# A change to a kernel

A Trainium2 kernel in raw Bass for eight cores. Each change is traced through the code before it is run; then its result is given, and at the end why.

## The inputs

From the reference program:

~~~python
kernel_name = 'mk_seq_preln_d1_jaxref_1024_17a599'
~~~

The reference program's inputs, by name, type and shape, before any split over the cores:

~~~text
L0_attn_x: float32 [8, 2048, 1024]
L0_attn_W_in: float32 [4096, 1024]
L0_attn_A_log: float32 [2048, 16]
L0_attn_W_B: float32 [16, 2048]
L0_attn_W_C: float32 [16, 2048]
L0_attn_W_dt: float32 [2048, 2048]
L0_attn_b_dt: float32 [2048]
L0_attn_D: float32 [2048]
L0_attn_output_gate: float32 [1]
L0_attn_W_out: float32 [1024, 2048]
L0_ffn_w_gate: float32 [4096, 1024]
L0_ffn_w_up: float32 [4096, 1024]
L0_ffn_w_down: float32 [1024, 4096]
~~~

## The kernel

This version passes the check below. Parts that the changes do not touch are left out, as marked.

~~~python
import contextlib
import numpy as np
import concourse.bass as bass
import concourse.mybir as mybir
from concourse.bass_utils import run_bass_kernel_spmd
F32 = mybir.dt.float32
F16 = mybir.dt.float16
BF16 = mybir.dt.bfloat16
FP8 = mybir.dt.float8e4
ALU = mybir.AluOpType
ACTF = mybir.ActivationFunctionType
AXX = mybir.AxisListType.X
L, D, E, N, II = 2048, 1024, 2048, 16, 4096
CH, NCH = 512, 4
EC, DC = E // 128, D // 128
SL = EC * N
END = NCH * SL
BEGIN, STOP = -80, END + 170
EPS = 1e-5
MAGIC = 12582912.0
MAGIC16 = 1536.0
CAP = 30.0
RA, RH, RC = 6, 6, 6
RF, RI = 5, 3
def spread(start, width, items):
    return [(start + i * width // len(items), it) for i, it in enumerate(items)]
def o_parts(p):
    return [(("o", p, h, d), s) for h in range(2) for d in range(2) for s in range(4)]
def gu_parts(p, halves):
    out = []
    for pairs in halves:
        for ic in range(8):
            for h in pairs:
                for kind in "gu":
                    out += [((kind, p, ic, 2 * h + i), 0) for i in range(2)]
    return out
def d_parts(p, h):
    return [(("d", p, h, d), s) for d in range(2) for s in range(8)]
def xz_parts(ch):
    return ([(("x", ch, c), 0) for c in range(EC)]
            + [(("z", ch, c), 0) for c in range(EC)])
def dt_parts(ch, c):
    return [(("dt", ch, c), s) for s in range(2)]
def stage_parts(ch):
# ... lines 45 to 55 left out
    for c in range(EC):
        ahead = ch * EC + c + 2
        items = dt_parts(ahead // EC, ahead % EC) if ahead < NCH * EC else []
        if ch == 0 and c % 2 == 1:
            items += [(("z", 0, j), 0) for j in (c, c + 1) if j < EC]
        rest = ffn[:nf[c]]
        ffn = ffn[nf[c]:]
        more = xz[:nx[c]]
        xz = xz[nx[c]:]
        if c == 13 and ch + 1 < NCH:
            more = more + [(("bc", ch + 1), s) for s in range(2)]
        if c == 14 and ch + 1 < NCH:
            more = more + [(("bt", ch + 1), 0)]
        out += spread(t0 + c * N, N, items + more + rest)
    return out
def first_parts():
    out = [(-50 + 2 * c, (("x", 0, c), 0)) for c in range(EC)]
    out += [(-18, (("bc", 0), 0)), (-17, (("bc", 0), 1)), (-15, (("bt", 0), 0))]
    for c in range(2):
        out += [(-13 + 2 * c + s, q) for s, q in enumerate(dt_parts(0, c))]
    return out + [(-8, (("z", 0, 0), 0))]
def last_parts():
    p = NCH - 1
    out = [(END + 8 + i + i // 8 * 6, q) for i, q in enumerate(o_parts(p))]
    out += [(END + 36 + i, q) for i, q in enumerate(gu_parts(p, [(0,), (1,)]))]
    out += [(END + 114 + i, q) for i, q in enumerate(d_parts(p, 0))]
    out += [(END + 136 + i, q) for i, q in enumerate(d_parts(p, 1))]
    return out
PARTS = first_parts()
# ... lines 85 to 90 left out
FIRST, FINAL = {}, {}
# ... lines 92 to 94 left out
PARTNER = {}
# ... lines 96 to 98 left out
while _i < len(_zg):
    a, b = _zg[_i], _zg[_i + 1] if _i + 1 < len(_zg) else None
    if b is not None and a[0] == b[0] and _at[b] - _at[a] <= 4:
        PARTNER[b] = a
        _i += 1
    _i += 1
BANKS = 3
BANK, BEFORE = {}, {}
EVICT = {}
SILU = {}
_free = [(-10**6, None)] * BANKS
_timed, _now = [], -10**6
for _t, (_key, _s) in PARTS:
    _t = _now = max(_t, _now)
    if _s == FIRST[_key]:
        _n = 2 if _key[0] in "od" else 1
        _order = sorted(range(BANKS), key=lambda b: _free[b][0])[:_n]
        _t = _now = max(_t, *(_free[b][0] + 1 for b in _order))
        BANK[_key] = _order
        BEFORE[_key] = [_free[b][1] for b in _order]
# ... lines 119 to 131 left out
PARTS = _timed
ORD = {part: i + 1 for i, (_, part) in enumerate(PARTS)}
SLOT = {part: t for t, part in PARTS}
def ends(key):
    return SLOT[key, FINAL[key]]
def part_value(key):
    return ORD[key, FINAL[key]]
AT = {e: {} for e in ("pe", "act", "dve", "pool", "sp")}
def put(engine, t, *what):
    AT[engine].setdefault(t, []).append(what)
for _t, (_key, _s) in PARTS:
    put("pe", _t, _key, _s)
ACT_ORD, DVE_ORD = {}, {}
# ... lines 145 to 150 left out
ZNUM = {k: n for n, k in enumerate(q[0] for _, q in PARTS if q[0][0] == "z")}
for _key in FINAL:
# ... lines 153 to 160 left out
    elif _key[0] == "bt":
        for q in range(4):
            _c0 = (_key[1] - 1) * SL + 15 * N if _key[1] else -12
            put("dve", max(_c0 + 4 * q + 4, _t + 1), "diag", _key[1], q)
            put("sp", max(_c0 + 4 * q + 5, _t + 1), "cload", _key[1], q)
    elif _key[0] == "u":
        put("dve", _t + 1, "peak", _key)
# ... lines 168 to 182 left out
for _p in range(NCH):
    _t1 = EVICT["u", _p, 7, 1][1]
    _t2 = EVICT["u", _p, 7, 3][1]
    for _h, _t in ((0, _t1), (1, max(_t2, _t1 + 4))):
        put("dve", _t + 2, "qscale", _p, _h)
        for i in range(2):
# ... lines 189 to 192 left out
XT = []
# ... lines 194 to 199 left out
for _p in range(NCH):
# ... lines 201 to 204 left out
    for _h in range(2):
        _d1 = EVICT["d", _p, 0, 1][1]
        _t = EVICT["u", _p, 7, 3][1] + 4 if _h == 0 else _d1 + 3
        if _p == 0:
            _t = max(_t, SL + 11 * N + 11)
        XT += [("d", 4 * _p + 2 * _h + i, _t + i, 0) for i in range(2)]
XUSE = {(k, tg): i for i, (k, tg, _, _) in enumerate(XT)}
for _k, _tg, _t, _t2 in XT:
    put("sp", _t, "xload", _k, _tg)
    if _k == "n":
        put("dve", _t2, "stat", "n", _tg)
        put("act", _t2 + 1, "rstd", "n", _tg)
        put("dve", _t2 + 1, "ln1", _tg)
        put("sp", _t2 + 2, "xnstore", _tg)
put("sp", BEGIN + 12, "xnturn", 0)
put("sp", -40, "xnturn", 1)
put("sp", 14 * N + 8, "xnturn", 2)
put("sp", SL + 14 * N + 8, "xnturn", 3)
PREP = []
for _i, (_pass, _m, _j) in enumerate([(a, m, j) for a in ("abs", "tern") for m in range(2)
                                      for j in range(32)]):
    PREP.append((_pass, _m, _j, 2 * _i))
for _i, (_pass, _m, _j) in enumerate([(a, 2, j) for a in ("abs", "tern")
                                      for j in range(32)]):
    PREP.append((_pass, _m, _j, SL + 5 * N + 2 + (_i * 96) // 64 + (6 if _i >= 32 else 0)))
NP0 = 128
for _i, (_pass, _m, _j, _t) in enumerate(PREP):
    put("sp", _t - (4 if _i < NP0 else 2), "pload", _i)
    put("act", _t, _pass, _i)
    if _pass == "abs" and _j == 31:
        put("dve", _t + 1 if _m == 2 else _t, "psum", _m)
    if _pass == "tern":
        put("dve", _t + 1, "tern", _i)
        put("sp", _t + 2, "pstore", _i)
NB = sorted([(t2, "n", tg) for k, tg, _, t2 in XT if k == "n"]
            + [(t, w[0], 4 * w[1] + w[2]) for t, ws in AT["dve"].items() for w in ws
               if w[0] == "ln2"])
NBUSE = {(k, i): n for n, (_, k, i) in enumerate(NB)}
NB_TERN = sum(t < PREP[NP0 + 32][3] for t, _, _ in NB)
assert all(t < PREP[NP0 + 32][3] or t > PREP[-1][3] + 2 for t, _, _ in NB)
LN = {w[1:]: n for n, w in enumerate(
    w for t in sorted(AT["dve"]) for w in AT["dve"][t] if w[0] == "stat")}
for _p in range(NCH):
    for _g in range(4):
        _t = (_p + 1) * SL + (6 if _g == 3 else _g + (3 if _p == 0 else -6))
        put("sp", _t, "yload", _p, _g)
for _k in range(NCH * EC):
    put("dve", _k * N + N + 3, "yev", _k)
    put("pool", _k * N + N + 3, "gate", _k)
    put("sp", _k * N + N + 4, "ystore", _k)
    put("sp", _k * N + N - 2, "zload", _k)
CASTS = ([("x", i) for i in range(4)] + [("dt", 0), ("z", 0), ("dt", 1), ("dt", 2),
         ("z", 1), ("dt", 3), ("dt", 4), ("z", 2), ("dt", 5), ("z", 3), ("dt", 6),
         ("dt", 7), ("o", 0), ("o", 1)])
CAST = {c: i for i, c in enumerate(CASTS)}
for _i in range(len(CASTS)):
    put("pool", BEGIN + _i if _i < 8 else 4 + 6 * (_i - 8), "cast", _i)
def tile_of(key, s):
    kind = key[0]
    if kind == "dt":
        return "F", ("wdt", key[1], key[2])
    if kind == "o":
        return "F", ("wo", key[1], key[2], key[3], s)
    if kind in "gu":
        h = key[3] // 2 if key[1] == NCH - 1 else 0
        return "F", ("w" + kind, key[1], h, key[2])
    if kind == "d":
        return "F", ("wd", key[1], key[2], key[3], s // 2)
    if kind in "xz":
        return "I", ("w" + kind, key[1], key[2])
    return None, None
RING = {"F": [], "I": []}
WIDX, NEED, DONE = {}, {}, {}
for _t, (_key, _s) in PARTS:
    _r, _w = tile_of(_key, _s)
    if _r:
        if _w not in WIDX:
            WIDX[_w] = len(RING[_r])
            RING[_r].append(_w)
            NEED[_w] = _t
        DONE[_w] = (_t, ORD[_key, _s])
for _r, _size, _lead in (("F", RF, 24), ("I", RI, 20)):
    for _i, _w in enumerate(RING[_r]):
        _t = max(NEED[_w] - _lead, BEGIN + 14)
        if _w[0:2] == ("wd", 0):
            _t = max(_t, PREP[-1][3] + 3)
        if _i >= _size:
            _t = max(_t, DONE[RING[_r][_i - _size]][0] + 1)
        assert _t < NEED[_w], (_w, _t, NEED[_w])
        put("sp", _t, "wload", _r, _i)
for _eng, _table in (("act", ACT_ORD), ("dve", DVE_ORD)):
    _n = 0
    for _t in sorted(AT[_eng]):
        for _w in AT[_eng][_t]:
            if _w[0] == "evict":
                _n += 2 if _w[1][0] in "od" else 1
                _table[_w[1]] = _n
def exp_value(tau):
    t = tau // 2 * 2 - 4
    return tau + 1 + min(max(t // 2, 0), (END - SL) // 2)
def u_value(j):
    return j + 1 + max(0, j - 2)
def y_value(q):
    return q + 1 + min(q + 3, END // 2)
def build_program():
    nc = bass.Bass("TRN2", target_bir_lowering=False)
    def given(name, shape):
        return nc.dram_tensor(name, shape, F32, kind="ExternalInput").ap()
    x_in = given("x", [L, D])
    w_in = given("w_in", [32 * 128, 1024])
    w_dt = given("w_dt", [16 * 128, 2048])
    w_out = given("w_out", [8 * 128, 2048])
    w_ffn = [given("w_g", [1024, 4096]), given("w_u", [1024, 4096]),
             given("w_d", [1024, 4096])]
    w_bc = given("w_bc", [128, EC * 32])
    a_log = given("a_log", [128, SL])
    b_dt = given("b_dt", [128, EC])
    d_vec = given("d_vec", [128, EC])
    gate = given("gate", [1])
    out = nc.dram_tensor("out", [L, D], F32, kind="ExternalOutput").ap()
    def kept(name, shape, dtype):
        return nc.dram_tensor(name, shape, dtype).ap()
    win_s = kept("win_s", [32 * 128, 1024], BF16)
    wdt_s = kept("wdt_s", [16 * 128, 2048], BF16)
    wout_s = kept("wout_s", [8 * 128, 2048], BF16)
    wq_s = [kept(f"wq{i}_s", [1024, 4096], FP8) for i in range(3)]
    xn_s = kept("xn_s", [NCH, DC, CH, 128], BF16)
    iq_s = kept("iq_s", [2 * NCH, DC, 256, 128], BF16)
    q2_s = kept("q2_s", [2 * NCH, 32, 256, 128], BF16)
    w_s = kept("w_s", [NCH * EC, 4, 128, 128], BF16)
    sz_s = kept("sz_s", [NCH * EC, 128, CH], BF16)
    yb_s = kept("yb_s", [NCH, EC, 128, CH], BF16)
    bc_s = kept("bc_s", [NCH, 32, CH], BF16)
    x1_s = kept("x1_s", [L, D], F32)
    base = contextlib.ExitStack()
    def keep(name, shape, dtype, **k):
        return base.enter_context(nc.sbuf_tensor(name, shape, dtype, **k))
    def region(rows):
        with contextlib.ExitStack() as es:
            return [es.enter_context(nc.sbuf_tensor(n, s, d, is_transpose_dest=t))
                    for n, s, d, t in rows]
    xnF = keep("xnF", [128, DC * CH], BF16, is_transpose_dest=True)
    xqF = keep("xqF", [128, DC * CH], BF16, is_transpose_dest=True)
    wT = [keep(f"wT{i}", [128, CH], BF16, is_transpose_dest=True) for i in range(3)]
    xs = keep("xs", [128, 2 * EC * CH], BF16)
    dtb = keep("dtb", [128, 3 * CH], BF16)
    wv = keep("wv", [128, CH], BF16)
    szb = keep("szb", [128, 2 * CH], BF16)
    szev = keep("szev", [128, 2 * CH], BF16)
    a_t = keep("a_t", [128, RA * CH], F32)
    H_t = keep("H_t", [128, RH * CH], F32)
    hc = keep("hc", [128, RC * CH], BF16)
    diag = keep("diag", [128, 4 * N * 128], BF16)
    Cb = keep("Cb", [128, N * CH], BF16)
    ysum = keep("ysum", [128, CH], F32)
    yb = keep("yb", [128, 2 * CH], BF16)
    xt = keep("xt", [128, 2 * D], F32)
    xc = keep("xc", [128, D], F32)
    nb = keep("nb", [128, 2 * D], BF16)
    wF = keep("wF", [128, RF * 2048], BF16)
    wI = keep("wI", [128, RI * 1024], BF16)
    spt = keep("spt", [128, CH], F32)
    A_all = keep("A_all", [128, SL], F32)
    h_state = keep("h_state", [128, SL], F32)
    wbc = keep("wbc", [128, EC * 32], BF16)
    BCsb = keep("BCsb", [32, CH], BF16)
    BT = keep("BT", [128, 4 * N], BF16)
    ident = keep("ident", [128, 128], BF16)
    ones = keep("ones", [128, 128], F32)
    D_all = keep("D_all", [128, EC], F32)
    bdt = keep("bdt", [128, EC], F32)
    bcap = keep("bcap", [128, EC], F32)
    cst = keep("cst", [128, 4], F32)
    cols = keep("cols", [128, 8], F32)
    gcol = keep("gcol", [128, 2], F32)
    acc = keep("acc", [128, 96], F32)
    asum = keep("asum", [128, 1], F32)
    st = keep("st", [128, 16], F32)
    lnc = keep("lnc", [128, 4], F32)
    sgam = keep("sgam", [128, 16], F32)
    suam = keep("suam", [128, 16], F32)
    beta = keep("beta", [128, 16], F32)
    qsc = keep("qsc", [128, 16], F32)
    pk = keep("pk", [128, 32], F32)
    pkm = keep("pkm", [128, 4], F32)
    (gu,) = region([("gu", [128, 4 * II], BF16, False)])
    (q2F,) = region([("q2F", [128, 4 * II], BF16, True)])
    (ybr,) = region([("ybr", [128, EC * CH], BF16, False)])
    pf0, p16a, p8a = region([("pf0", [128, 4 * 1024], F32, False),
                             ("p16a", [128, 2 * 1024], BF16, False),
                             ("p8a", [128, 4 * 1024], FP8, False)])
    u_ps = base.enter_context(nc.psum_tensor("u_ps", [128, 2048], F32))
    y_ps = base.enter_context(nc.psum_tensor("y_ps", [128, CH], F32))
    ps = [base.enter_context(nc.psum_tensor(f"ps{i}", [128, CH], F32))
          for i in range(BANKS)]
    sem = nc.alloc_semaphore
    def sems(name, n):
        return [sem(f"{name}{i}") for i in range(n)]
    s_con, s_aexp, s_ident, s_ready = (sem(n) for n in ("con", "aexp", "ident", "ready"))
    s_cast = sems("cast", len(CASTS))
    s_wbc = sem("wbc_in")
    s_scan, s_exp, s_hc, s_uy = (sem(n) for n in ("scan", "exp", "hc", "uy"))
    s_part, s_actev, s_dveev = sem("part"), sem("actev"), sem("dveev")
    s_soft, s_w, s_wst, s_wt = sem("soft"), sem("wmul"), sem("wst"), sems("wt", 3)
# ... lines 409 to 423 left out
    def blk(t, i, w=CH):
        return t[:, i * w:(i + 1) * w]
    def u_tile(tau):
        pair = u_ps[:, tau // 2 % 2 * 1024:tau // 2 % 2 * 1024 + 1024]
        return pair.rearrange("p (t n) -> p t n", n=2)[:, :, tau % 2]
    def slots(engine):
        for t in range(BEGIN, STOP):
            yield t, AT[engine].get(t, [])
    def pbuf(i):
        return blk(pf0, i % 4, 1024) if i < NP0 else blk(xt, (i - NP0) % 2, D)
    def p16buf(i):
        if i < NP0:
            return blk(p16a, i % 2, 1024)
        return blk(nb, i % 2, D)
    def p8buf(i):
        if i < NP0:
            return blk(p8a, i % 4, 1024)
        return xc[:, :].bitcast(FP8)[:, i % 4 * 1024:i % 4 * 1024 + 1024]
    def sync_program(sp):
# ... lines 443 to 447 left out
        def x_free(i):
            if i < 2:
                return
            kind, tg = XT[i - 2][0:2]
            if kind == "n":
                sp.wait_ge(s_ln1, tg + 1)
            elif kind == "o":
                sp.wait_ge(s_x1st[i % 2], 16 * (tg // 2 + 1))
                sp.wait_ge(s_ln2, tg + 1)
            else:
                sp.wait_ge(s_outst[i % 2], 16 * (tg // 2 + 1))
        def x_load(kind, tg):
            i = XUSE[kind, tg]
            x_free(i)
            rows = slice(tg * 128, tg * 128 + 128)
            if kind == "d":
                sp.wait_ge(s_x1st[i % 2], 16 * (tg // 2 + 1))
                if tg < 4:
                    sp.wait_ge(s_pact, len(PREP))
                    sp.wait_ge(s_pdve, 96)
            src = x1_s if kind == "d" else x_in
            sp.dma_start(out=blk(xt, i % 2, D), in_=src[rows, :]
                         ).then_inc(s_xl[i % 2], 16)
        def xn_store(tg):
            n = NBUSE["n", tg]
            sp.wait_ge(s_ln1, tg + 1)
            sp.dma_start(out=xn_s[tg // 4, :, tg % 4 * 128:tg % 4 * 128 + 128, :]
                         .rearrange("d t j -> t d j"),
                         in_=blk(nb, n % 2, D).rearrange("t (d j) -> t d j", j=128)
                         ).then_inc(s_nbst[n % 2], 16)
        def xn_turn(ch):
            for tg in (4 * ch + 2, 4 * ch + 3):
                n = NBUSE["n", tg]
                sp.wait_ge(s_nbst[n % 2], 16 * (n // 2 + 1))
            if ch > 1:
                sp.wait_ge(s_part, part_value(("z", ch - 1, EC - 1)))
            dst = xqF if ch == 0 else xnF
            sp.dma_start(out=dst[:, :], in_=xn_s[ch].rearrange("d t j -> (d t) j"),
                         transpose=True).then_inc(s_xnF, 16)
# ... lines 487 to 524 left out
        def w_store(key):
            k = key[1] * EC + key[2]
            sp.wait_ge(s_w, k + 1)
            sp.dma_start(out=w_s[k].rearrange("b d t -> d b t"),
                         in_=wv[:, :].rearrange("d (b t) -> d b t", b=4)
                         ).then_inc(s_wst, 16)
        def w_turn(key):
            k = key[1] * EC + key[2]
            sp.wait_ge(s_wst, 16 * (k + 1))
            if k >= 3:
                sp.wait_ge(s_uy, u_value((k - 3) * 8 + 7))
            sp.dma_start(out=wT[k % 3][:, :], in_=w_s[k].rearrange("b d t -> (b d) t"),
                         transpose=True).then_inc(s_wt[k % 3], 16)
        def z_store(key):
            k, n = key[1] * EC + key[2], ZNUM[key]
            sp.wait_ge(s_actev, ACT_ORD[key])
            sp.dma_start(out=sz_s[k], in_=blk(szev, n % 2)).then_inc(s_szst[n % 2], 16)
        def z_load(k):
            n = ZNUM["z", k // EC, k % EC]
            sp.wait_ge(s_szst[n % 2], 16 * (n // 2 + 1))
            if k >= 2:
                sp.wait_ge(s_yb, k - 1)
            sp.dma_start(out=blk(szb, k % 2), in_=sz_s[k]).then_inc(s_szl[k % 2], 16)
        def bc_store(ch):
            sp.wait_ge(s_actev, ACT_ORD["bc", ch])
            sp.dma_start(out=bc_s[ch], in_=BCsb[:, :]).then_inc(s_bcst, 16)
        def c_load(ch, q):
            sp.wait_ge(s_bcst, 16 * (ch + 1))
            if ch > 0:
                sp.wait_ge(s_hc, ch * SL - N + 4 * q + 4)
            sp.dma_start(out=Cb[:, 4 * q * CH:(4 * q + 4) * CH]
                         .rearrange("p (n t) -> p n t", n=4),
                         in_=bc_s[ch, N + 4 * q:N + 4 * q + 4, :].partition_broadcast(128)
                         ).then_inc(s_cb[q], 16)
        def y_store(k):
            sp.wait_ge(s_yb, k + 1)
            sp.dma_start(out=yb_s[k // EC, k % EC], in_=blk(yb, k % 2)
                         ).then_inc(s_ybst[k % 2], 16)
# ... lines 563 to 576 left out
        def x1_store(p, b):
            tg = 4 * p + b
            i = XUSE["o", tg]
            sp.wait_ge(s_dveev, DVE_ORD["o", p, b // 2, 1])
            sp.dma_start(out=x1_s[tg * 128:tg * 128 + 128, :], in_=blk(xt, i % 2, D)
                         ).then_inc(s_x1st[i % 2], 16)
        def iq_store(p, b):
            tg = 4 * p + b
            n = NBUSE["ln2", tg]
            sp.wait_ge(s_ln2, tg + 1)
            sp.dma_start(out=iq_s[tg // 2, :, b % 2 * 128:b % 2 * 128 + 128, :]
                         .rearrange("d t j -> t d j"),
                         in_=blk(nb, n % 2, D).rearrange("t (d j) -> t d j", j=128)
                         ).then_inc(s_nbst[n % 2], 16)
        def iq_turn(p, h):
            for b in (2 * h, 2 * h + 1):
                n = NBUSE["ln2", 4 * p + b]
                sp.wait_ge(s_nbst[n % 2], 16 * (n // 2 + 1))
            if h == 0:
                if p > 0:
                    sp.wait_ge(s_part, part_value(("u", p - 1, 7, 3)))
                else:
                    sp.wait_ge(s_part, part_value(("z", 0, EC - 1)))
            sp.dma_start(out=blk(xqF, h, 2048),
                         in_=iq_s[2 * p + h].rearrange("d t j -> (d t) j"),
                         transpose=True).then_inc(s_xqF, 16)
        def q2_store(p, b):
            sp.wait_ge(s_q2, 4 * p + b + 1)
            sp.dma_start(out=q2_s[2 * p + b // 2, :, b % 2 * 128:b % 2 * 128 + 128, :]
                         .rearrange("k t j -> t k j"),
                         in_=blk(gu, b, II).rearrange("t (k j) -> t k j", j=128)
                         ).then_inc(s_q2st[b // 2], 16)
        def q2_turn(p, h, half):
            sp.wait_ge(s_q2st[h], 32 * (p + 1))
            at = h * 8192 + half * 4096
            sp.dma_start(out=q2F[:, at:at + 4096],
                         in_=q2_s[2 * p + h, 16 * half:16 * half + 16]
                         .rearrange("k t j -> (k t) j"),
                         transpose=True).then_inc(s_q2F[h], 16)
        def out_store(p, b):
            tg = 4 * p + b
            i = XUSE["d", tg]
            sp.wait_ge(s_dveev, DVE_ORD["d", p, b // 2, 1])
            sp.dma_start(out=out[tg * 128:tg * 128 + 128, :], in_=blk(xt, i % 2, D)
                         ).then_inc(s_outst[i % 2], 16)
        def p_load(i):
            m, j = PREP[i][1:3]
            if i < NP0:
                if i >= 4:
                    sp.wait_ge(s_pact, i - 3)
                    if PREP[i - 4][0] == "tern":
                        sp.wait_ge(s_p16, i - 4 - 64 + 1)
                s = s_pl0[i % 4]
            else:
                n = i - NP0
                if n == 0:
                    sp.wait_ge(s_ln2, 4)
                    for s in s_x1st:
                        sp.wait_ge(s, 32)
                if n >= 2:
                    sp.wait_ge(s_pact, i - 1)
                    if PREP[i - 2][0] == "tern":
                        sp.wait_ge(s_p16, i - 2 - 96 + 1)
                s = s_pl1[n % 2]
            rows = slice(j // 4 * 128, j // 4 * 128 + 128)
            sp.dma_start(out=pbuf(i),
                         in_=w_ffn[m][rows, j % 4 * 1024:j % 4 * 1024 + 1024]
                         ).then_inc(s, 16)
        def p_store(i):
            m, j = PREP[i][1:3]
            v = i - 64 if i < NP0 else i - 96
            sp.wait_ge(s_pdve, v + 1)
            rows = slice(j // 4 * 128, j // 4 * 128 + 128)
            s = s_pst0 if i < NP0 else s_pst1
            sp.dma_start(out=wq_s[m][rows, j % 4 * 1024:j % 4 * 1024 + 1024],
                         in_=p8buf(i)).then_inc(s[i % 4], 16)
        for t, work in slots("sp"):
            for w in work:
                if w[0] == "wload":
                    w_load(*w[1:])
                elif w[0] == "xload":
                    x_load(*w[1:])
                elif w[0] == "xnstore":
                    xn_store(w[1])
                elif w[0] == "xnturn":
                    xn_turn(w[1])
                elif w[0] == "wstore":
                    w_store(w[1])
                elif w[0] == "wturn":
                    w_turn(w[1])
                elif w[0] == "zstore":
                    z_store(w[1])
                elif w[0] == "zload":
                    z_load(w[1])
                elif w[0] == "bcstore":
                    bc_store(w[1][1])
                elif w[0] == "cload":
                    c_load(*w[1:])
                elif w[0] == "ystore":
                    y_store(w[1])
                elif w[0] == "yload":
                    y_load(*w[1:])
                elif w[0] == "x1store":
                    x1_store(*w[1:])
                elif w[0] == "iqstore":
                    iq_store(*w[1:])
                elif w[0] == "iqturn":
                    iq_turn(*w[1:])
                elif w[0] == "q2store":
                    q2_store(*w[1:])
                elif w[0] == "q2turn":
                    q2_turn(*w[1:])
                elif w[0] == "outstore":
                    out_store(*w[1:])
                elif w[0] == "pload":
                    p_load(w[1])
                else:
                    p_store(w[1])
        for s in s_outst:
            sp.wait_ge(s, 16 * 8)
    def gpsimd_program(gp):
        gp.memset(ident[:, :], 1.0)
        gp.drain()
        gp.affine_select(ident[:, :], ident[:, :], [[-1, 128]], ALU.is_equal, 0.0,
                         base=0, channel_multiplier=1).then_inc(s_ident, 1)
        gp.dma_start(out=wbc[:, :], in_=w_bc[:, :]).then_inc(s_wbc, 16)
        def cast(i):
            kind, j = CASTS[i]
            if i >= 3:
                gp.wait_ge(s_cast[i - 3], 16)
            if kind in "xz":
                r = slice((j + (4 if kind == "z" else 0)) * 512,
                          (j + (4 if kind == "z" else 0)) * 512 + 512)
                dst, src = win_s, w_in
            elif kind == "dt":
                r, dst, src = slice(j * 256, j * 256 + 256), wdt_s, w_dt
            else:
                r, dst, src = slice(j * 512, j * 512 + 512), wout_s, w_out
            gp.dma_start(out=dst[r, :], in_=src[r, :]).then_inc(s_cast[i], 16)
        for t, work in slots("pool"):
            for w in work:
                if w[0] == "cast":
                    cast(w[1])
            if 0 <= t < END:
                if t % SL < N and t % 4 == 0:
                    gp.wait_ge(s_cb[t % SL // 4], 16 * (t // SL + 1))
                gp.wait_ge(s_scan, t + 1)
                gp.tensor_tensor(blk(hc, t % RC), blk(H_t, t % RH), blk(Cb, t % N),
                                 ALU.mult).then_inc(s_hc, 1)
            for w in work:
                if w[0] == "gate":
                    k = w[1]
                    gp.wait_ge(s_yev, k + 1)
                    gp.wait_ge(s_szl[k % 2], 16 * (k // 2 + 1))
                    if k >= 2:
                        gp.wait_ge(s_ybst[k % 2], 16 * (k // 2))
                    gp.tensor_tensor(blk(yb, k % 2), ysum[:, :], blk(szb, k % 2),
                                     ALU.mult).then_inc(s_yb, 1)
    def scalar_program(sc):
        sc.preload_act_table_set("natural_log_exp_and_others")
        sc.wait_ge(s_con, 64)
        sc.activation(A_all[:, :], A_all[:, :], ACTF.Exp).then_inc(s_aexp, 1)
        sc.activation(gcol[:, 0:1], gcol[:, 0:1], ACTF.Exp, scale=-1.0
                      ).then_inc(s_aexp, 1)
        sc.wait_ge(s_ready, 2)
        def carry(tau):
            sc.wait_ge(s_scan, tau + 2)
            if tau + 1 < END - SL:
                at = tau % SL
                r = tau % RH
                src = H_t[:, r * CH:(r + 2) * CH].rearrange("p (n t) -> p n t", n=2)
                sc.copy(h_state[:, at:at + 2], src[:, :, CH - 1]).then_inc(s_exp, 1)
        def decay(tau):
            k = tau // N
            if tau % N == 0:
                sc.wait_ge(s_dveev, DVE_ORD["dt", k // EC, k % EC])
            sc.activation(blk(a_t, tau % RA), blk(dtb, k % 3), ACTF.Exp,
                          scale=A_all[:, tau % SL:tau % SL + 1]).then_inc(s_exp, 1)
        def soft(step, key):
            k = key[1] * EC + key[2]
            c = key[2]
            if step == "relu":
                sc.wait_ge(s_part, part_value(key))
                if k > 0:
                    sc.wait_ge(s_w, k)
                sc.activation(spt[:, :], ps[BANK[key][0]][:, :], ACTF.Relu,
                              bias=bcap[:, c:c + 1], scale=-1.0).then_inc(s_soft, 1)
            elif step == "dexp":
                sc.wait_ge(s_soft, 3 * k + 1)
                sc.activation(spt[:, :], spt[:, :], ACTF.Exp, bias=cst[:, 0:1],
                              scale=-1.0).then_inc(s_soft, 1)
            else:
                sc.wait_ge(s_soft, 3 * k + 2)
                sc.activation(spt[:, :], spt[:, :], ACTF.Ln, bias=cst[:, 1:2]
                              ).then_inc(s_soft, 1)
        def evict(key):
            src = ps[BANK[key][0]]
            sc.wait_ge(s_part, part_value(key))
            if key[0] == "x":
                ch, c = key[1:]
                if ch >= 2 and c == 0:
                    sc.wait_ge(s_yev, (ch - 1) * EC - 1)
                if ch >= 2 and c == EC - 1:
                    sc.wait_ge(s_yev, (ch - 1) * EC)
                sc.copy(blk(xs, ch % 2 * EC + c), src[:, :]).then_inc(s_actev, 1)
            elif key[0] == "bc":
                if key[1] > 0:
                    sc.wait_ge(s_bcst, 16 * key[1])
                    sc.wait_ge(s_part, part_value(("bt", key[1] - 1)))
                sc.copy(BCsb[:, :], src[0:32, :]).then_inc(s_actev, 1)
            elif key[0] == "z":
                n = ZNUM[key]
                if n >= 2:
                    sc.wait_ge(s_szst[n % 2], 16 * (n // 2))
                sc.activation(blk(szev, n % 2), src[:, :], ACTF.Silu
                              ).then_inc(s_actev, 1)
            else:
                _, p, ic, b = key
                if ic == 0:
                    sc.wait_ge(s_ln2, 4 * p + b + 1)
                sc.activation(blk(gu, b * 8 + ic), src[:, :], ACTF.Silu,
                              scale=sgam[:, 4 * p + b:4 * p + b + 1]
                              ).then_inc(s_actev, 1)
        def rstd(kind, tg):
            n = LN[kind, tg]
            sc.wait_ge(s_var, n + 1)
            sc.activation(lnc[:, 1:2], lnc[:, 1:2], ACTF.Ln, bias=cst[:, 3:4]
                          ).then_inc(s_rstd, 1)
            sc.wait_ge(s_rstd, 2 * n + 1)
            sc.activation(lnc[:, 1:2], lnc[:, 1:2], ACTF.Exp, scale=-0.5
                          ).then_inc(s_rstd, 1)
        def tile_in(i):
            if i < NP0:
                sc.wait_ge(s_pl0[i % 4], 16 * (i // 4 + 1))
            else:
                sc.wait_ge(s_pl1[(i - NP0) % 2], 16 * ((i - NP0) // 2 + 1))
        def mean_pass(i):
            m, j = PREP[i][1:3]
            tile_in(i)
            sc.activation(pbuf(i), pbuf(i), ACTF.Abs,
                          accum_out=acc[:, m * 32 + j:m * 32 + j + 1]
                          ).then_inc(s_pact, 1)
        def value_pass(i):
            m = PREP[i][1]
            tile_in(i)
            sc.wait_ge(s_mcol, m + 1)
            sc.activation(pbuf(i), pbuf(i), ACTF.Identity, bias=cst[:, 2:3],
                          scale=cols[:, 2 * m + 1:2 * m + 2]).then_inc(s_pact, 1)
        for t, work in slots("act"):
            if t % 2 == 0:
                if 2 <= t <= END:
                    carry(t - 2)
                if 0 <= t + 4 < END:
                    decay(t + 4)
                    decay(t + 5)
            silu = [w for w in work if w[0] == "evict" and w[1][0] in "zg"]
            for w in work:
                if w[0] in ("relu", "dexp", "dln"):
# ... lines 835 to 849 left out
    def vector_program(ve):
# ... lines 851 to 865 left out
        def moments(kind, tg):
            i = XUSE[kind, tg]
            tile = blk(xt, i % 2, D)
            if kind == "n":
                ve.wait_ge(s_xl[i % 2], 16 * (i // 2 + 1))
            else:
                ve.wait_ge(s_dveev, DVE_ORD["o", tg // 4, tg % 4 // 2, 1])
            ve.bn_stats(st[:, 0:6], tile[:, 0:512])
            ve.bn_stats(st[:, 6:12], tile[:, 512:1024])
            ve.drain()
            ve.bn_aggr(lnc[:, 0:2], st[:, 0:12])
            ve.drain().then_inc(s_var, 1)
        def nb_free(n):
            if n >= 2:
                ve.wait_ge(s_nbst[n % 2], 16 * (n // 2))
        def ln1(tg):
            i, n = XUSE["n", tg], NBUSE["n", tg]
            tile = blk(xt, i % 2, D)
            nb_free(n)
            ve.wait_ge(s_rstd, 2 * LN["n", tg] + 2)
            ve.tensor_scalar(blk(nb, n % 2, D), tile, lnc[:, 0:1], lnc[:, 1:2],
                             ALU.subtract, ALU.mult).then_inc(s_ln1, 1)
        def ln2(p, b):
# ... lines 889 to 895 left out
            ve.drain()
            ve.tensor_reduce(lnc[:, 2:3], xc[:, :], AXX, ALU.max,
                             apply_absolute_value=True)
            ve.drain()
# ... lines 900 to 915 left out
        def evict(key):
            kind = key[0]
            src = ps[BANK[key][0]]
            if kind == "dt":
# ... lines 920 to 923 left out
                ve.scalar_tensor_tensor(blk(dtb, k % 3), src[:, :], bdt[:, c:c + 1],
                                        spt[:, :], ALU.add, ALU.max
                                        ).then_inc(s_dveev, 1)
                if k > 0:
# ... lines 928 to 938 left out
            elif kind == "ms":
                m = key[1]
                ve.tensor_scalar(cols[:, 2 * m:2 * m + 1], src[:, 0:1],
                                 1.0 / (D * II), 1e-5, ALU.mult, ALU.max
                                 ).then_inc(s_dveev, 1)
                ve.drain()
                ve.reciprocal(cols[:, 2 * m + 1:2 * m + 2], cols[:, 2 * m:2 * m + 1])
                ve.drain().then_inc(s_mcol, 1)
            elif kind == "u":
                _, p, ic, b = key
                tg = 4 * p + b
                s = blk(gu, b * 8 + ic)
                ve.wait_ge(s_actev, ACT_ORD["g", p, ic, b])
                ve.scalar_tensor_tensor(s, src[:, :], suam[:, tg:tg + 1], s,
                                        ALU.mult, ALU.mult).then_inc(s_dveev, 1)
            else:
                _, p, h, d = key
                for j in range(2):
                    tg = 4 * p + 2 * h + j
                    i = XUSE[kind, tg]
                    tile = xt[:, i % 2 * D + d * 512:i % 2 * D + d * 512 + 512]
                    col = gcol[:, 1:2] if kind == "o" else beta[:, tg:tg + 1]
                    if d == 0:
                        ve.wait_ge(s_xl[i % 2], 16 * (len(
                            [q for q in range(i + 1) if q % 2 == i % 2])))
                    ve.scalar_tensor_tensor(tile, ps[BANK[key][j]][:, :], col, tile,
                                            ALU.mult, ALU.add).then_inc(s_dveev, 1)
        def peak(key):
            _, p, ic, b = key
            ve.wait_ge(s_dveev, DVE_ORD[key])
            ve.tensor_reduce(pk[:, b * 8 + ic:b * 8 + ic + 1], blk(gu, b * 8 + ic), AXX,
                             ALU.max, apply_absolute_value=True).then_inc(s_peak, 1)
        def q_scale(p, h):
            g = slice(4 * p + 2 * h, 4 * p + 2 * h + 2)
            m = pkm[:, 0:2]
            ve.drain()
            ve.tensor_reduce(m, pk[:, h * 16:h * 16 + 16]
                             .rearrange("t (b o) -> t b o", b=2), AXX, ALU.max)
            ve.drain()
            ve.tensor_scalar_max(m, m, 1e-5)
            ve.drain()
            ve.tensor_scalar(beta[:, g], m, 1.0 / 127.0, cols[:, 4:5],
                             ALU.mult, ALU.mult)
            ve.reciprocal(qsc[:, g], m)
            ve.drain()
            ve.tensor_scalar_mul(qsc[:, g], qsc[:, g], 127.0)
            ve.drain().then_inc(s_qs, 1)
        def quantise(p, b):
            tg = 4 * p + b
            v = blk(gu, b, II)
            v16 = v.bitcast(F16)
            ve.tensor_scalar(v16, v, qsc[:, tg:tg + 1], MAGIC16, ALU.mult, ALU.add)
            ve.drain()
            ve.tensor_scalar_add(v, v16, -MAGIC16).then_inc(s_q2, 1)
        def diagonal(ch, q):
            ve.wait_ge(s_dveev, DVE_ORD["bt", ch])
            if ch == 0:
                ve.wait_ge(s_ident, 1)
            else:
                ve.wait_ge(s_uy, u_value((ch * SL - N + 4 * q + 2) // 2))
            for i in range(2):
                dst = diag[:, :].rearrange("t (b q j n) -> t b q j n", b=4, q=8, n=2)[
                    :, :, 2 * q + i, :, :]
                col = BT[:, :].rearrange("t (b q n) -> t b q n", b=4, n=2)[
                    :, :, 2 * q + i, :]
                for b in range(4):
                    o = ve.tensor_tensor(
                        dst[:, b, :, :], ident[:, :].unsqueeze(2).to_broadcast([128, 128, 2]),
                        col[:, b, :].unsqueeze(1).to_broadcast([128, 128, 2]), ALU.mult)
            ve.drain().then_inc(s_diag, 1)
        def mean_sum(m):
            ve.wait_ge(s_pact, 32 * (m + 1) if m < 2 else NP0 + 32)
            if m > 0:
                ve.wait_ge(s_mcol, m)
            ve.reduce_sum(asum[:, :], acc[:, 32 * m:32 * m + 32], AXX
                          ).then_inc(s_asum, 1)
        def ternary(i):
            v = i - 64 if i < NP0 else i - 96
            ve.wait_ge(s_pact, i + 1)
            if i >= NP0:
                for j, s in enumerate(s_nbst):
                    ve.wait_ge(s, 16 * ((NB_TERN + 1 - j) // 2))
                if v >= 68:
                    ve.wait_ge(s_pst1[i % 4], 16 * ((v - 64) // 4))
            elif v >= 4:
                ve.wait_ge(s_pst0[i % 4], 16 * (v // 4))
            ve.drain()
            ve.tensor_scalar(p16buf(i), pbuf(i), MAGIC, 1.0, ALU.subtract, ALU.min
                             ).then_inc(s_p16, 1)
            ve.drain()
            ve.tensor_scalar(p8buf(i), p16buf(i), -1.0, None, ALU.max, saturate=False
                             ).then_inc(s_pdve, 1)
        def y_evict(k):
            ve.wait_ge(s_uy, y_value(8 * k + 7))
            if k > 0:
                ve.wait_ge(s_yb, k)
            ve.scalar_tensor_tensor(ysum[:, :], blk(xs, k // EC % 2 * EC + k % EC),
                                    D_all[:, k % EC:k % EC + 1], y_ps[:, :],
                                    ALU.mult, ALU.add).then_inc(s_yev, 1)
        def scan(tau):
            if tau % 2 == 0:
                ve.wait_ge(s_uy, u_value(tau // 2))
                ve.wait_ge(s_exp, exp_value(tau + 1))
            at = tau % SL
            ve.tensor_tensor_scan(blk(H_t, tau % RH), blk(a_t, tau % RA), u_tile(tau),
                                  h_state[:, at:at + 1], ALU.mult, ALU.add
                                  ).then_inc(s_scan, 1)
        for t, work in slots("dve"):
            for w in work:
                if w[0] == "stat":
                    moments(*w[1:])
                elif w[0] == "ln1":
                    ln1(w[1])
                elif w[0] == "ln2":
                    ln2(*w[1:])
                elif w[0] == "evict":
                    evict(w[1])
                elif w[0] == "peak":
                    peak(w[1])
                elif w[0] == "qscale":
                    q_scale(*w[1:])
                elif w[0] == "q2":
                    quantise(*w[1:])
                elif w[0] == "diag":
                    diagonal(*w[1:])
                elif w[0] == "psum":
                    mean_sum(w[1])
                elif w[0] == "tern":
                    ternary(w[1])
                else:
                    y_evict(w[1])
            if 0 <= t < END:
                scan(t)
    def tensor_program(te):
        te.wait_ge(s_ident, 1)
        te.wait_ge(s_ready, 2)
        def bank_free(key):
            for before in BEFORE[key]:
                if before is not None:
                    if EVICT[before][0] == "act":
                        te.wait_ge(s_actev, ACT_ORD[before])
                    else:
                        te.wait_ge(s_dveev, DVE_ORD[before])
        def weights(key, s):
            ring, w = tile_of(key, s)
            i = WIDX[w]
            if ring == "F":
                te.wait_ge(s_wf[i % RF], 16 * (i // RF + 1))
                return blk(wF, i % RF, 2048)
            te.wait_ge(s_wi[i % RI], 16 * (i // RI + 1))
            return blk(wI, i % RI, 1024)
        def part(key, s):
            kind = key[0]
            if s == 0:
                bank_free(key)
            b0 = ps[BANK[key][0]]
            if kind == "dt":
                _, ch, c = key
                wt = weights(key, s)
                if c == 0 and s == 0:
                    te.wait_ge(s_actev, ACT_ORD["x", ch, EC - 1])
                for k in range(8 * s, 8 * s + 8):
                    m = te.matmul(b0[:, :], blk(wt, k, 128), blk(xs, ch % 2 * EC + k),
                                  start=(k == 0), stop=(k == EC - 1))
            elif kind in "xz":
                _, ch, c = key
                wt = weights(key, s)
                if kind == "x" and c == 0:
                    te.wait_ge(s_xnF, 16 * (ch + 1))
                src = xqF if ch == 0 else xnF
                for k in range(DC):
                    m = te.matmul(b0[:, :], blk(wt, k, 128), blk(src, k),
                                  start=(k == 0), stop=(k == DC - 1))
            elif kind == "bc":
                ch = key[1]
                if s == 0:
                    te.wait_ge(s_wbc, 16)
                    te.wait_ge(s_actev, ACT_ORD["x", ch, EC - 1])
                for k in range(8 * s, 8 * s + 8):
                    m = te.matmul(b0[0:32, :], blk(wbc, k, 32),
                                  blk(xs, ch % 2 * EC + k),
                                  start=(k == 0), stop=(k == EC - 1))
            elif kind == "bt":
                te.wait_ge(s_actev, ACT_ORD["bc", key[1]])
                for b in range(4):
                    m = te.matmul(b0[:, b * 32:b * 32 + 32], blk(BCsb, b, 128),
                                  ident[0:32, 0:32], start=True, stop=True)
            elif kind == "ms":
                te.wait_ge(s_asum, key[1] + 1)
                m = te.matmul(b0[:, 0:1], ones[:, :], asum[:, :], start=True, stop=True)
            elif kind in "gu":
                _, p, ic, b = key
                wt = weights(key, s).bitcast(FP8)
                if kind == "g" and ic == 0 and b % 2 == 0:
                    te.wait_ge(s_xqF, 16 * (2 * p + b // 2 + 1))
                for k in range(DC):
                    at = b // 2 * 2048 + k * 256 + b % 2 * 128
                    m = te.matmul(b0[:, :], xqF[:, at:at + 128], blk(wt, k),
                                  start=(k == 0), stop=(k == DC - 1))
            elif kind == "o":
                _, p, h, d = key
                wt = weights(key, s)
                if h == 0 and d == 0 and s == 0:
                    te.wait_ge(s_ybr, 64 * (p + 1))
                for k in range(4):
                    for j in range(2):
                        at = (4 * s + k) * CH + (2 * h + j) * 128
                        m = te.matmul(ps[BANK[key][j]][:, :], ybr[:, at:at + 128],
                                      blk(wt, k), start=(s == 0 and k == 0),
                                      stop=(s == 3 and k == 3))
            else:
                _, p, h, d = key
                wt = weights(key, s).bitcast(FP8)
                if d == 0 and s == 0:
                    te.wait_ge(s_q2F[h], 32 * (p + 1))
                for k in range(4):
                    for j in range(2):
                        at = h * 8192 + (4 * s + k) * 256 + j * 128
                        m = te.matmul(ps[BANK[key][j]][:, :], q2F[:, at:at + 128],
                                      blk(wt, s % 2 * 4 + k),
                                      start=(s == 0 and k == 0),
                                      stop=(s == 7 and k == 3))
            m.then_inc(s_part, 1)
        def y_pair(q):
            te.wait_ge(s_hc, 2 * q + 2)
            if q % 8 == 0 and q > 0:
                te.wait_ge(s_yev, q // 8)
            for tau in (2 * q, 2 * q + 1):
                m = te.matmul(y_ps[:, :], ident[:, :], blk(hc, tau % RC),
                              start=(tau % N == 0), stop=(tau % N == N - 1))
            m.then_inc(s_uy, 1)
        def u_pair(j):
            k = j // 8
            if j % 8 == 0:
                te.wait_ge(s_wt[k % 3], 16 * (k // 3 + 1))
            if k % EC == 0 and j % 2 == 0:
                te.wait_ge(s_diag, 4 * (k // EC) + j % 8 // 2 + 1)
            if j >= 2:
                te.wait_ge(s_scan, 2 * j - 2)
            for b in range(4):
                at = j % 2 * 1024 + b * 256
                dg = (b * 8 + j % 8) * 256
                m = te.matmul(u_ps[:, at:at + 256], blk(wT[k % 3], b, 128),
                              diag[:, dg:dg + 256], start=True, stop=True)
            m.then_inc(s_uy, 1)
        for t, work in slots("pe"):
            if t % 2 == 0:
                if 0 <= t - 4 < END:
                    y_pair((t - 4) // 2)
                if 0 <= t + 2 < END:
                    u_pair((t + 2) // 2)
            for key, s in work:
                part(key, s)
    with nc.Block() as block:
        block.sync(sync_program)
        block.gpsimd(gpsimd_program)
        block.scalar(scalar_program)
        block.vector(vector_program)
        block.tensor(tensor_program)
    return nc
def tiles(w, rows, cols):
    r, k = w.shape
    t = w.reshape(r // rows, rows, k // cols, cols // 128, 128)
    return np.ascontiguousarray(t.transpose(0, 2, 4, 3, 1)).reshape(-1, cols // 128 * rows)
def kernel(L0_attn_x, L0_attn_W_in, L0_attn_A_log, L0_attn_W_B, L0_attn_W_C,
           L0_attn_W_dt, L0_attn_b_dt, L0_attn_D, L0_attn_output_gate,
           L0_attn_W_out, L0_ffn_w_gate, L0_ffn_w_up, L0_ffn_w_down):
    def f(a):
        return np.asarray(a, dtype=np.float32)
    xs = np.ascontiguousarray(f(L0_attn_x))
    by_tile = lambda v: np.ascontiguousarray(
        f(v).reshape(EC, 128, -1).transpose(1, 0, 2).reshape(128, -1))
    bc = np.concatenate([f(L0_attn_W_B), f(L0_attn_W_C)], axis=0)
    weights = {
        "w_in": tiles(f(L0_attn_W_in), 128, 1024),
        "w_dt": tiles(f(L0_attn_W_dt), 128, 2048),
        "w_out": tiles(f(L0_attn_W_out), 512, 512),
        "w_g": tiles(f(L0_ffn_w_gate), 512, 1024),
        "w_u": tiles(f(L0_ffn_w_up), 512, 1024),
        "w_d": tiles(f(L0_ffn_w_down), 512, 1024),
        "w_bc": tiles(bc, 32, 2048),
        "a_log": by_tile(L0_attn_A_log),
        "b_dt": by_tile(L0_attn_b_dt),
        "d_vec": by_tile(L0_attn_D),
        "gate": np.ascontiguousarray(f(L0_attn_output_gate)),
    }
    nc = build_program()
    in_maps = []
    for b in range(8):
        m = {"x": np.ascontiguousarray(xs[b])}
        m.update(weights)
        in_maps.append(m)
    res = run_bass_kernel_spmd(nc, in_maps, core_ids=list(range(8)))
    return np.stack([np.asarray(r["out"], dtype=np.float32)
                     for r in res.results], axis=0)
~~~

## The check

Each version is built for the chip and then run in the instruction-level simulator with its race detector on. The run must end, and the outputs must be finite and agree with the reference within bounds. A version can fail by a data race, a semaphore race, a deadlock, NaN or inf, wrong values, a read of memory that it has not written, or a refusal by the build. The simulator fills memory that was never written with NaN and refuses most reads of bytes that still belong to an earlier tile. The race detector takes semaphore waits and drains, with what follows from them, as order. Queue order serves between TensorE's matmuls and transposes, except in the row-tile case below; on another engine it does not order a compute instruction's write after an earlier compute instruction's read, whatever the distance. It also counts as data races, when nothing orders them, two engines on one PSUM bank and 32-partition quadrant, reads included; two matmuls from different row tiles of one tiling mode into one bank and quadrant; and two Pool instructions in which different Q7 cores both read or both write the same 16 partitions, the cores being counted from each operand's start partition. A wait on an engine's compute instruction covers its earlier compute instructions. Most reads of SBUF or PSUM bytes last written under another tensor's name are refused, padding included.

## Change 1, to the kernel above

~~~diff
--- before.py
+++ after.py
@@ -303,9 +303,9 @@
     t = tau // 2 * 2 - 4
     return tau + 1 + min(max(t // 2, 0), (END - SL) // 2)
 def u_value(j):
-    return j + 1 + max(0, j - 2)
+    return j + 1 + max(0, j - 3)
 def y_value(q):
-    return q + 1 + min(q + 3, END // 2)
+    return q + 1 + min(q + 4, END // 2)
 def build_program():
     nc = bass.Bass("TRN2", target_bir_lowering=False)
     def given(name, shape):
@@ -1183,10 +1183,10 @@
             m.then_inc(s_uy, 1)
         for t, work in slots("pe"):
             if t % 2 == 0:
+                if 0 <= t + 2 < END:
+                    u_pair((t + 2) // 2)
                 if 0 <= t - 4 < END:
                     y_pair((t - 4) // 2)
-                if 0 <= t + 2 < END:
-                    u_pair((t + 2) // 2)
             for key, s in work:
                 part(key, s)
     with nc.Block() as block:
~~~

### Trace

1. The diff, in order.
- `u_value(j)`: the y term drops from `max(0, j - 2)` to `max(0, j - 3)`; thresholds on `s_uy`.
- `y_value(q)`: the u term rises from `q + 3` to `q + 4`; also `s_uy`.
- PE slot loop: in each even slot `u_pair((t + 2) // 2)` now precedes `y_pair((t - 4) // 2)`. Touched: `u_ps`, `y_ps`, `hc`, `wT`, `diag`, `s_uy`. Shapes and sizes are unchanged.

2. Do the new counts match the new order? `u_pair(j)` runs in slot 2j-2 and `y_pair(q)` in slot 2q+4, so slot 2j-2 holds u j and y j-3. With u first, y pairs 0..j-4 precede u j: j-3 of them. For j=3, slot 4, the value is 4+0=4; for j=10 it is 11+7=18. Before y q, u pairs 0..q+3 have run, q+4 of them: q=0 gives 1+4=5, following directly on u_pair(3) at 4. END=1024, so u ends at j=511; the last y, q=511, gets 512+512=1024, all increments. Both formulas are exact, and only PE increments `s_uy`.

3. Can the swap deadlock? `u_pair(j)` waits `te.wait_ge(s_scan, 2 * j - 2)`, which is scans through 2j-3. Scan 2j-3 needs u_pair(j-2), already issued. Its `s_exp` wait rests on decays and carries that wait on earlier scans. At a chunk start, u_pair(128) waits `s_diag`; diag(1,0) waits `u_value((256-16+2)//2)`, u_pair(121), earlier too. The printed lines show no cycle.

4. Are the `u_ps` halves safe? u_pair(j) overwrites the half used by pair j-2, read by scans 2j-4 and 2j-3, and its own wait covers both. Closed. `wT` and `diag` reuse both wait on `u_value` of the last reader, which step 2 found exact. `y_ps` restarts only after `s_yev`, still inside `y_pair`.

5. Which waits protect the six `H_t` slots? `scan(tau)` writes `blk(H_t, tau % RH)`, last filled by scan tau-6 and read by Pool in `gp.tensor_tensor(blk(hc, t % RC), blk(H_t, t % RH), ...)` at t=tau-6. The scan itself waits only `s_uy` and `s_exp`, not `s_hc`. The `s_hc` wait sits in `y_pair`: `te.wait_ge(s_hc, 2 * q + 2)`.
- Before: u_pair(tau/2) followed y_pair(tau/2-3), giving s_hc >= tau-4, so products through tau-5 were done. For the scan pair tau, tau+1 that is exactly enough.
- After: the nearest earlier one is y_pair(tau/2-4), giving s_hc >= tau-6, so products through tau-7 only.

First trip: scan 6 waits `u_value(3)`=4, met by u_pair(3) before y_pair(0). Product 0 may still be reading `H_t` slot 0. Middle trip: scan 20 waits u_pair(10), behind y_pair(6), s_hc >= 14, products 0..13; product 14 reads slot 2, the slot scan 20 writes.

6. Does another path restore that order? `exp_value(tau + 1)` reaches only ACT's decays through tau+1, issued in ACT slot tau-4, and carries waiting on `s_scan`; neither follows y_pair(tau/2-3) in PE slot tau-2. A DVE evict waiting `s_part` on a part issued after that y_pair would, but only when it falls within a slot or two of the scan. In the first blocks of chunk 0 the dt stream offers one DVE evict per 16 slots, and y_evict also comes once per 16. The exact spread lines and parts of evict are left out, but they cannot cover all eight scan pairs of a block. The question of step 5 ends in an unordered read and write.

7. Does `hc` have the same dependence? Pool writes `hc` slot tau%6 after `s_scan >= tau+1`. The old reader is y_pair(tau/2-3), matmul tau-6. Scan tau formerly implied that pair was finished, through u_pair; now it implies only y_pair(tau/2-4). Thus Pool product 6 can overwrite `hc` slot 0 while y_pair(0) reads it: a second WAR hazard, between Pool and TensorE.

8. The Trainium skill (architecture page) states that engines run independently and are ordered only through semaphores, so nominal slots give no order across DVE, Pool and PE. The thresholds are right and no hang shows, but the order for `H_t` and `hc` reuse came transitively from y preceding u and is lost. The detector should report it first near tau=6; corrupted values would be secondary and timing dependent. The forecast is a data race.

Verdict before the run: it fails with a data race (chance of passing: 4 in 100).

### Result

The version failed with a data race.

~~~text
RaceCondition: Single-core race (core 0)
WRITE(H_t) without proper synchronization with prior op READ(H_t) which is Pool instruction #16, but this WRITE is only synchronized with Pool instructions through #6.
Prior Instruction I-2959 :  PL TensorTensor out=[dt.bfloat16@hc_set:[[3072, 128], [1, 512]]] in=[dt.float32@H_t_set:[[3072, 128], [1, 512]], dt.bfloat16@Cb_set:[[8192, 128], [1, 512]]] op=AluOpType.mult  update:S[hc]++1
Current Instruction I-9304 : DVE TensorScalarPtr out=[dt.float32@H_t_set:[[3072, 128], [1, 512]]] in=[dt.float32@a_t_set:[[3072, 128], [1, 512]], dt.float32@h_state_set+6:[[256, 128], [1, 1]], dt.float32@u_ps_set+1024:[[2048, 128], [2, 512]]] op0=AluOpType.mult reverse0=False op1=AluOpType.add reverse1=False apply_transpose=False is_tensor_scalar_addr=False is_scalar_tensor_tensor=True is_tensor_tensor_scan=True negate_second_output=False  update:S[scan]++1
~~~

## Trying a fix

Step 5 found this: `h_state_set+6` and `u_ps_set+1024` mark the current write as scan 6, into `H_t` slot 0; Pool's read #16 is product 0, with order only through #6. Step 7's `hc` reuse needs its own wait, in Pool; scan needs one on `s_hc`.

~~~diff
--- before.py
+++ after.py
@@ -722,4 +722,6 @@
                     gp.wait_ge(s_cb[t % SL // 4], 16 * (t // SL + 1))
                 gp.wait_ge(s_scan, t + 1)
+                if t >= RC and t % 2 == 0:
+                    gp.wait_ge(s_uy, y_value((t - RC) // 2))
                 gp.tensor_tensor(blk(hc, t % RC), blk(H_t, t % RH), blk(Cb, t % N),
                                  ALU.mult).then_inc(s_hc, 1)
@@ -1040,4 +1042,6 @@
                 ve.wait_ge(s_uy, u_value(tau // 2))
                 ve.wait_ge(s_exp, exp_value(tau + 1))
+                if tau >= RH:
+                    ve.wait_ge(s_hc, tau - RH + 2)
             at = tau % SL
             ve.tensor_tensor_scan(blk(H_t, tau % RH), blk(a_t, tau % RA), u_tile(tau),
~~~

Scans tau and tau+1 now wait for products through tau-5, the old readers of their `H_t` slots. Products t and t+1 wait for y_pair(t/2-3), the old reader of their `hc` slots. Both orders held transitively before the change, and y_pair(t/2-3) needs only products through t-5, so no cycle appears. The u-first order and its counts stay. The remaining risk is a left-out line that leaned on the old order. Chance of passing: 90 in 100.

The patched version passed the check.

The run confirms that both waits together pass, with u still first; it proves neither hunk alone and was not made on a chip. The patch cures both reuse hazards. The even scan also waits for product tau-5, which only scan tau+1 needs. In the forecast, "needs only products through t-5" is incomplete: `y_pair` can also wait on `s_yev`. An `s_hc` wait in `u_pair` could guard `H_t`, but would hold the u matmuls.

## Why change 1 failed

What protected these lines before the change was the PE order: `u_pair(j)` followed `y_pair(j-3)`, so the scan's wait on `s_uy` also implied that y pair's `s_hc` wait. The rule comes from the code and the Trainium skill's architecture page: engines run in parallel and only semaphores order them. A chip could give wrong values if Pool lagged, since the scan would overwrite state not yet multiplied (not run).

The trace in hindsight. The forecast of the trace was right, and step 5 decided it.

Recounted: u_pair(3) gives 4 and u_pair(10) gives 18, y_pair(511) gives 1024, `s_hc` >= tau-4 before and tau-6 after, and product 14 shares slot 2 with scan 20.

Step 6 rested on left-out lines (the spread of parts, parts of evict). The result settles the doubt for scan 6 only. Step 7's second hazard on `hc` is not reported by the message; the code supports it, and the patched version guards it with the added Pool wait, which no run tested alone.

To carry over. When two steps of one engine are swapped and the semaphore counts are corrected, check which waits inside the moved step other engines relied on indirectly: here the `s_hc` wait in `y_pair` protected the reuse of `H_t`, and y before u protected `hc`.
